# A change to a kernel

A Trainium2 kernel in raw Bass. Each change is traced through the code before it is run; then its result is given, and at the end why.

## The inputs

From the reference program:

~~~python
kernel_name = 'mk_conv_attn_hybrid_d4_conv_nchw512_r4_17e2eb'
~~~

The reference program's inputs, by name, type and shape:

~~~text
x: float32 [2, 128, 32, 32]
L0_conv_bn1_g: float32 [128]
L0_conv_bn1_b: float32 [128]
L0_conv_bn2_g: float32 [128]
L0_conv_bn2_b: float32 [128]
L0_conv_qw: float32 [8, 16, 16]
L0_conv_kw: float32 [8, 16, 16]
L0_conv_vw: float32 [8, 16, 16]
L0_conv_out_w: float32 [128, 128]
L0_conv_out_b: float32 [128]
L0_conv_off_dw_w: float32 [16, 1, 6, 6]
L0_conv_off_dw_b: float32 [16]
L0_conv_off_pw_w: float32 [2, 16]
L0_conv_cpb_w1: float32 [2, 32]
L0_conv_cpb_b1: float32 [32]
L0_conv_cpb_w2: float32 [32, 32]
L0_conv_cpb_b2: float32 [32]
L0_conv_cpb_w3: float32 [32, 1]
L0_conv_cpb_b3: float32 [1]
L0_conv_mlp_w1: float32 [512, 128]
L0_conv_mlp_b1: float32 [512]
L0_conv_mlp_w2: float32 [128, 512]
L0_conv_mlp_b2: float32 [128]
L1_conv_gn_w: float32 [128]
L1_conv_gn_b: float32 [128]
L1_conv_wq: float32 [128, 128]
L1_conv_bq: float32 [128]
L1_conv_wk: float32 [128, 128]
L1_conv_bk: float32 [128]
L1_conv_wv: float32 [128, 128]
L1_conv_bv: float32 [128]
L1_conv_wo: float32 [128, 128]
L1_conv_bo: float32 [128]
L2_attn_W_qkv: float32 [128, 384]
L2_attn_rel_table: float32 [257, 16]
L2_attn_W_out: float32 [128, 128]
L2_attn_b_out: float32 [128]
L2_ffn_W1: float32 [512, 128]
L2_ffn_b1: float32 [512]
L2_ffn_W2: float32 [512, 512]
L2_ffn_b2: float32 [512]
L2_ffn_W3: float32 [128, 512]
L2_ffn_b3: float32 [128]
L3_attn_Wq: float32 [64, 128]
L3_attn_Wk: float32 [64, 128]
L3_attn_Wv: float32 [128, 128]
L3_attn_Wg: float32 [128, 128]
L3_attn_Wgk1: float32 [16, 128]
L3_attn_Wgk2: float32 [64, 16]
L3_attn_bgk2: float32 [64]
L3_attn_g_norm_w: float32 [32]
L3_attn_Wo: float32 [128, 128]
L3_ffn_expert_sel: float32 [32, 128]
L3_ffn_keys: float32 [32, 128, 32]
L3_ffn_values: float32 [32, 32, 128]
~~~

## The kernel

This version passes the check below. Parts that the changes do not touch are left out, as marked.

~~~python
from contextlib import ExitStack
import numpy as np
import concourse.bass as bass
from concourse import mybir
F32 = mybir.dt.float32
I32 = mybir.dt.int32
ALU = mybir.AluOpType
ACT = mybir.ActivationFunctionType
AX = mybir.AxisListType
P = 128
NB = 2
PIX = 1024
T = NB * PIX
CH = 512
# ... lines 15 to 19 left out
        self.nc, self.ctx, self.sems, self.number = nc, ctx, {}, Stage.count
        Stage.count += 1
        ctx.callback(self.leave)
    def sb(self, name, shape, dt=F32):
        return self.ctx.enter_context(self.nc.sbuf_tensor(name, shape, dt))
    def sem(self, name):
        if name not in self.sems:
            self.sems[name] = self.nc.alloc_semaphore("%s_%d" % (name, self.number))
        return self.sems[name]
# ... lines 29 to 45 left out
        self.eng, self.sem, self.n = eng, sem, 0
# ... lines 47 to 59 left out
        self.parts, self.at, self.n = [], {}, 0
# ... lines 61 to 64 left out
        self.at[name] = (self.n, a.shape[0], a.shape[1])
# ... lines 66 to 71 left out
        self.tile, self.at = tile, at
# ... lines 73 to 75 left out
HEADS = 8
DH = 16
HW = 32
HK = 8
KEYS = HK * HK
TAPS = 36
PADW = HW + 2
HID = 32
PAIRS = HEADS // 2
BATCHES = 8
HALF = PIX // 2
# ... lines 87 to 109 left out
    w1 = np.zeros((2, NB, PAIRS, 2, 2, 2, PAIRS, 2, 2, 2, HID), np.float32)
# ... lines 111 to 118 left out
    w3 = np.zeros((4, HID, BATCHES, HID), np.float32)
# ... lines 120 to 152 left out
RING = NB * PAIRS * 4 * P
# ... lines 154 to 171 left out
def place(c):
    return c // 8, c // 4 % 2, c % 4
def rows_sum(pool, A, B, H1R, c):
    n, half, i = place(c)
# ... lines 176 to 178 left out
    n, half, i = place(c)
# ... lines 180 to 191 left out
def l0_prepare(st, block, X, PS, W, first, rest, KM, VM, Q, A, WORK, F, NEGC, negb2, x_in, x_dram):
    sb, sem = st.sb, st.sem
    B, H1R = position_rows(WORK)
    SPARE = WORK[:, 2 * RING:]
    s1 = sb("l0_s1", [P, 1])
    part = lambda at, n: SPARE[:, at:at + n]
    XN = part(0, T)
# ... lines 199 to 202 left out
    ones = sb("l0_ones", [P, P])
    off = sb("l0_off", [P, NB, KEYS])
# ... lines 205 to 228 left out
        pool.memset(ones[:], 1.0).then_inc(sem("ones"), 1)
# ... lines 230 to 264 left out
        dve.wait_ge(sem("tanh"), 1)
# ... lines 266 to 272 left out
        dve.tensor_tensor(spread, bc(px[:], 1, HEADS), bc(W["first"], 2, KEYS), ALU.mult).then_inc(sem("spread"), 1)
# ... lines 274 to 327 left out
        act.activation(V[:], PS[:, ZED, 0:KEYS], ACT.Tanh).then_inc(sem("tanh"), 1)
# ... lines 329 to 334 left out
        act.activation(mag, mag, ACT.Ln, bias=1.0).then_inc(sem("logs"), 1)
# ... lines 336 to 355 left out
        for part in range(2):
# ... lines 357 to 376 left out
        for _ in range(5):
# ... lines 378 to 388 left out
        for _ in range(2):
# ... lines 390 to 394 left out
        pe.wait_ge(sem("off"), 1)
# ... lines 396 to 404 left out
        pe.wait_ge(sem("tanh"), 1)
        pe.wait_ge(sem("ones"), 1)
# ... lines 407 to 460 left out
    sb, sem = st.sb, st.sem
    D = sb("sc_d", [P, NB * PAIRS, HW])
    B, H1R = position_rows(WORK)
    at = lambda k, n: WORK[:, RING + k * 2 * HALF:RING + (k + n) * 2 * HALF]
# ... lines 465 to 635 left out
        sb, sem = st.sb, st.sem
# ... lines 637 to 752 left out
def l0_mlp(nc, X, PS, W, loads):
    with ExitStack() as ctx:
        st = Stage(nc, ctx)
        sb, sem = st.sb, st.sem
        s2 = sb("ml_s2", [P, 1])
        XN = sb("ml_xn", [P, T])
        H = sb("ml_h", [P, 2, 4, CH])
# ... lines 760 to 807 left out
ITILES = PIX // P
# ... lines 809 to 818 left out
def l1_attention(nc, X, PS, W, loads):
    with ExitStack() as ctx:
        st = Stage(nc, ctx)
        sb, sem = st.sb, st.sem
# ... lines 823 to 830 left out
        HF = sb("a1_hf", [P, T])
# ... lines 832 to 840 left out
        O = HF[:].rearrange("p (t c) -> p t c", c=P)
# ... lines 842 to 1013 left out
def layer_norm(nc, name, X, XN, PS, centre, mean, eps, loads=None, table=None):
    with ExitStack() as ctx:
        st = Stage(nc, ctx)
        sb, sem = st.sb, st.sem
# ... lines 1018 to 1079 left out
def l2_attention(nc, XN, PS, W, scratch, loads):
    with ExitStack() as ctx:
        st = Stage(nc, ctx)
        sb, sem = st.sb, st.sem
        Qm = sb("r_q", [P, 2, 2, T])
        K = sb("r_k", [P, 2, NB, KSLOTS, P])
        VA = sb("r_v", [P, NB, ITILES, VROW])
# ... lines 1087 to 1094 left out
        O = XN.rearrange("p (t c) -> p t c", c=P)
# ... lines 1096 to 1101 left out
BLOCKS = ((0, 1, 2, 3, 4, 5, 6, 7), (0, 1, 2, 3, 4, 5, 6, 7), (1, 2, 3, 0, 4, 5, 6, 7), (2, 3, 4, 0, 1, 5, 6, 7),
# ... lines 1103 to 1108 left out
PROJECTED = ("q", "q", "q", "q") + ("d",) * 8 + ("q", "q", "q", "q") + ("d",) * 8 + ("k", "x") * 4 + ("v",) * 4
ON_ACT = [(g - KSLOT0) // 2 % 2 == (g - KSLOT0) % 2 if kind in "kx" else g % 2 == 0
          for KSLOT0 in (24,) for g, kind in enumerate(PROJECTED)]
def l2_project(nc, st, block, PS, W, XN, Qm, K, VA, RD):
    sem = st.sem
    BANKS = 8
# ... lines 1115 to 1120 left out
    index = lambda g: PROJECTED[:g].count(PROJECTED[g])
# ... lines 1122 to 1126 left out
    def _(pe):
        for g, kind in enumerate(PROJECTED):
# ... lines 1129 to 1131 left out
            bank, n = PS[:, g % BANKS], index(g)
# ... lines 1133 to 1163 left out
    def _(act):
        for g, kind in enumerate(PROJECTED):
# ... lines 1166 to 1168 left out
            bank, n = PS[:, g % BANKS], index(g)
# ... lines 1170 to 1176 left out
            elif kind == "k":
                a, b = divmod(n, NB)
                half = 0 if a else 2 * P
# ... lines 1180 to 1191 left out
    def _(dve):
        for g, kind in enumerate(PROJECTED):
# ... lines 1194 to 1196 left out
            bank, n = PS[:, g % BANKS], index(g)
# ... lines 1198 to 1204 left out
            elif kind == "k":
                a, b = divmod(n, NB)
                half = 0 if a else 2 * P
# ... lines 1208 to 1219 left out
    def _(pool):
        pool.memset(RD[:, :, :, ROW - 1:ROW], 0.0).then_inc(sem("tail"), 1)
        pool.memset(VA[:], 0.0).then_inc(sem("va"), 1)
        ones = VA[:, :, :, 0:HEADS * (DH + 1)].rearrange("p b j (h d) -> p (b j) h d", d=DH + 1)[:, :, :, DH:DH + 1]
        pool.wait_ge(sem("va"), 1)
        pool.memset(ones, 1.0).then_inc(sem("va"), 1)
def l2_heads(nc, st, block, PS, W, scratch, Qm, K, VA, RD, band, raw, mx, rden, E, PT, OG, O, loads):
    sem = st.sem
# ... lines 1228 to 1231 left out
    place = lambda s: (s // ITILES, s // ITILES % NB, s % ITILES)
# ... lines 1233 to 1246 left out
    def _(pe):
# ... lines 1248 to 1252 left out
        def scores(s):
# ... lines 1254 to 1257 left out
            for part in range(2):
                for a in range(2):
                    if part == len(RUNS[a][t]):
                        continue
                    r, at = rows(h, a)
                    slot, n = RUNS[a][t][part]
                    col = part and CH - n * P
# ... lines 1265 to 1274 left out
        def back(s):
            i, b, t = place(s)
            for h in range(2):
                at = [BLOCKS[t].index(4 * h + j) for j in range(4)]
# ... lines 1279 to 1325 left out
    def _(act):
# ... lines 1327 to 1332 left out
        def exp(s):
# ... lines 1334 to 1337 left out
            for a in range(2):
                act.activation(E[:, t % 2, a * CH:(a + 1) * CH], PS[:, 2 * (t % 2) + a], ACT.Exp,
                               bias=mx[:, t % 2:t % 2 + 1], scale=-1.0).then_inc(sem("exp"), 1)
        def back_out(s):
# ... lines 1342 to 1345 left out
            act.activation(PT[:, t // GT, 0:4, t % GT], PS[:, 4].rearrange("p (j i) -> p j i", i=P),
                           ACT.Copy).then_inc(sem("pt_act"), 1)
        def group_out(s):
# ... lines 1349 to 1351 left out
            act.activation(OG[:], PS[:, 7], ACT.Copy).then_inc(sem("og"), 1)
# ... lines 1353 to 1362 left out
    def _(dve):
        def top(s):
# ... lines 1365 to 1369 left out
            dve.tensor_reduce(raw[:, one], v[:, lo:hi], AX.X, ALU.min).then_inc(sem("far"), 1)
# ... lines 1371 to 1427 left out
HB = 4
# ... lines 1429 to 1431 left out
DT = 1.0 / (PIX - 1)
CLOSE = 2.0 ** -18
def integration(nodes, times):
# ... lines 1435 to 1442 left out
    for n in range(nodes):
        if n == 0:
            a = lambda v: v[1]
        elif n == 1:
# ... lines 1447 to 1451 left out
def l2f_pack(w):
    p = Pack()
    L = lambda n: w["L2_ffn_" + n]
    p.add("w1", L("W1").T)
    p.add("w2", L("W2").T.reshape(HB, P, HB * P).transpose(1, 0, 2))
    p.add("w3", L("W3").T.reshape(HB, P, P).transpose(1, 0, 2))
    p.add("b1", L("b1").reshape(HB, P).T)
    p.add("b2", L("b2").reshape(HB, P).T)
    p.add("b3", L("b3").reshape(P, 1))
    p.add("b3_row", np.tile(L("b3").reshape(1, P), (NB * NODES, 1)))
# ... lines 1462 to 1464 left out
    p.add("to_nodes", np.tile(nodes, (2, 1)))
    p.add("b2_lift", np.concatenate([np.zeros_like(nodes), row * np.ones((1, NB * NODES), np.float32)]))
    steps = np.tile(integration(NODES, np.arange(PIX) * DT), (NB, 1))
    b2 = np.zeros((32, PIX), np.float32)
    b2[0, :HB * P] = L("b2")
    p.add("to_steps", np.concatenate([steps, b2]))
# ... lines 1471 to 1477 stand in the diff
        N = NB * NODES
        HALF_H = HB * P // 2
        HEAD = sb("g_head", [P, NB])
        X0 = sb("g_x0", [P, NB])
        C = sb("g_centred", [P, NB])
        SQ = sb("g_square", [P, NB])
        R = sb("g_r", [P, NB])
        AO = sb("g_ao", [P, CH])
        YN = sb("g_y", [P, N])
        BASE = sb("g_base", [P, N])
        H1 = sb("g_h1", [P, HB, N])
        H2 = sb("g_h2", [P, HALF_H])
        G = sb("g_g", [P, HB, N])
# ... lines 1491 to 1496 stand in the diff
            link = Chain(dve, sem("dve_chain"))
            dve.wait_ge(sem("heads"), 1)
            dve.tensor_copy(HEAD[:], PS[:, 0, 0:NB * P:P]).then_inc(sem("head_out"), 1)
            dve.wait_ge(sem("x0"), 1)
            dve.scalar_tensor_tensor(X0[:], PS[:, 1, 0:NB], NORM["b_out"], X[:, 0:T:PIX], ALU.add, ALU.add
# ... lines 1502 to 1504 left out
            dve.tensor_tensor(SQ[:], C[:], C[:], ALU.mult).then_inc(sem("square"), 1)
            dve.wait_ge(sem("root"), 1)
            link(dve.tensor_tensor(Y0[:], C[:], R[:], ALU.mult))
            dve.tensor_copy(both(YN[:]), bc(Y0[:], 2, NODES)).then_inc(sem("y"), 1)
            dve.scalar_tensor_tensor(both(BASE[:]), both(W["node_times"]), W["b3"], bc(Y0[:], 2, NODES), ALU.mult, ALU.add
# ... lines 1510 to 1515 stand in the diff
                if g < GUESSES - 1:
                    dve.tensor_tensor(YN[:], PS[:, MOVED, 0:N], BASE[:], ALU.add).then_inc(sem("y"), 1)
                else:
                    dve.tensor_tensor(F[:], PS[0:N, MOVED, 0:P], W["b3_row"], ALU.add).then_inc(sem("f"), 1)
                n = g // 2
# ... lines 1521 to 1523 left out
                else:
                    dve.wait_ge(sem("out"), n + 1)
                    x = X[:, n * CH:(n + 1) * CH]
                    dve.scalar_tensor_tensor(x, PS[:, OUT], NORM["b_out"], x, ALU.add, ALU.add).then_inc(sem("x_out"), 1)
            for n in range(0, NCH, 2):
                dve.wait_ge(sem("steps"), n + 1)
                dve.tensor_scalar(Y[:, n * CH:(n + 1) * CH], PS[:, STEPS[n]], Y0[:, n // 2:n // 2 + 1], None, ALU.add)
        @block.scalar
        def _(act):
            act.wait_ge(sem("var"), 1)
            act.activation(R[:], PS[:, 4, 0:NB], ACT.Ln, bias=NORM["eps"]).then_inc(sem("log"), 1)
# ... lines 1535 to 1537 left out
            for g in range(GUESSES):
                for k in range(HB):
                    act.wait_ge(sem("z1"), g * HB + k + 1)
                    act.activation(H1[:, k], PS[:, FIRST[k], 0:N], ACT.Tanh, bias=W["b1"][:, k:k + 1]
                                   ).then_inc(sem("h1"), 1)
                act.wait_ge(sem("z2"), g + 1)
                act.activation(H2[:], PS[:, 1, 0:HALF_H], ACT.Tanh).then_inc(sem("h2"), 1)
                act.wait_ge(sem("g"), g + 1)
                act.activation(G[:, 2:4].rearrange("p m n -> p (m n)"), PS[:, 4, 0:2 * N], ACT.Copy
# ... lines 1547 to 1551 left out
        def _(pe):
# ... lines 1553 to 1571 left out
            pe.matmul(PS[:, 1, 0:NB], NORM["w_out"], HEAD[:], start=True, stop=True).then_inc(sem("x0"), 1)
            keep_clock()
            pe.wait_ge(sem("x0_out"), 1)
            pe.matmul(PS[:, 3, 0:NB], NORM["centre"], X0[:], start=True, stop=True).then_inc(sem("centred"), 1)
            keep_clock()
            pe.wait_ge(sem("square"), 1)
            pe.matmul(PS[:, 4, 0:NB], NORM["mean"], SQ[:], start=True, stop=True).then_inc(sem("var"), 1)
            keep_clock()
            keep_clock()
            for g in range(GUESSES):
# ... lines 1582 to 1589 left out
                for m in range(HB):
                    pe.wait_ge(sem("h1"), g * HB + m + 1)
                    for h in range(2):
                        c = m * HB * P + h * HALF_H
                        ins = pe.matmul(PS[N * h:N * h + N, 1, 0:HALF_H], H1[:, m], W["w2"][:, c:c + HALF_H], start=False,
                                        stop=(m == HB - 1), tile_position=(0, N * h), skip_group_check=True)
                ins.then_inc(sem("z2"), 1)
                last = g == GUESSES - 1
                pe.wait_ge(sem("h2"), g + 1)
                for j in range(2):
                    for h in range(2):
                        half = slice(N * h, N * h + N)
                        ins = pe.matmul(PS[:, 3 + h, j * N:j * N + N], H2[half, j * P:(j + 1) * P],
                                        W["ident" if last else "to_nodes"][half], start=True, stop=True,
# ... lines 1604 to 1609 left out
                for m in range(HB):
                    pe.wait_ge(sem("g_act" if m // 2 else "g_dve"), g + 1)
                    w3 = W["w3"][:, m * P:(m + 1) * P]
                    if last:
                        ins = pe.matmul(PS[0:N, MOVED, 0:P], G[:, m], w3, start=(m == 0), stop=(m == HB - 1))
                    else:
                        ins = pe.matmul(PS[:, MOVED, 0:N], w3, G[:, m], start=(m == 0), stop=(m == HB - 1))
                ins.then_inc(sem("moved"), 1)
# ... lines 1618 to 1621 left out
            pe.wait_ge(sem("f"), 1)
            for n in range(NCH):
                if STEPS[n] == OUT:
                    pe.wait_ge(sem("x_out"), NCH)
                r, c = n // 2 * NODES, n % 2 * CH
                pe.matmul(PS[:, STEPS[n]], F[r:r + NODES], W["to_steps"][r:r + NODES, c:c + CH], start=True, stop=True,
# ... lines 1628 to 1634 stand in the diff
        Z = sb("s_z", [P, 2, CH])
        KS = sb("s_k", [P, 2, CH])
# ... lines 1637 to 1642 stand in the diff
        gap = sb("s_gap", [P, NB])
        size = sb("s_size", [P, NB, 2])
        limit = sb("s_limit", [P, NB])
# ... lines 1646 to 1665 stand in the diff
            loads(sp)
        @block.tensor
        def _(pe):
# ... lines 1669 to 1712 stand in the diff
                pe.matmul(PS[0:1, 0, 0:1], off[:, 1:2], ones[:, 0:1], start=False, stop=True).then_inc(sem("count"), 1)
                keep_clock(1)
                reg_wait(pe, sem("flag"), sweep + 1, sem("pe_passed"))
                pe.reg_load(end, flag[0:1, 0:1])
        @block.scalar
        def _(act):
# ... lines 1719 to 1732 stand in the diff
                        act.activation(chunk(Y, b, c), chunk(NEW, b, c), ACT.Copy).then_inc(sem("y"), 1)
                reg_wait(act, sem("flag"), sweep + 1, sem("act_passed"))
                act.reg_load(end, flag[0:1, 0:1])
# ... lines 1736 to 1806 stand in the diff
                reg_wait(dve, sem("flag"), sweep + 1, sem("dve_passed"))
                dve.reg_load(end, flag[0:1, 0:1])
def l2_trajectory(nc, X, X2, O, PS, W, NORM, loads):
# ... lines 1810 to 1817 stand in the diff
GC = 16
GLOW = 16
CPT = P // GC
GD = GH * GK
def l3a_pack(w):
    p = Pack()
# ... lines 1824 to 1838 left out
    p.add("hmask", np.kron(np.eye(NB * GH), np.ones((GK, 1))).astype(np.float32))
    p.add("cmask", np.kron(np.eye(CPT), np.ones((GC, 1))).astype(np.float32))
    p.add("causal", np.kron(np.eye(CPT), np.triu(np.ones((GC, GC)))).astype(np.float32))
    return p
def l3_gates(nc, PS, W, XN, QE, KE, KD, V, QM, decay):
    with ExitStack() as ctx:
        st = Stage(nc, ctx)
        sb, sem = st.sb, st.sem
        low = sb("ga_low", [GLOW, T])
# ... lines 1848 to 1858 left out
        def _(pe):
            for k, name in enumerate(("wq", "wk")):
                for h in range(2):
                    for b in range(NB):
                        c = b * PIX + h * CH
                        ins = pe.matmul(PS[GD * b:GD * b + GD, 2 * k + h], W[name], XN[:, c:c + CH], start=True, stop=True,
                                        skip_group_check=True)
                    ins.then_inc(sem("qk"), 1)
            for n in range(NCH):
                pe.matmul(PS[0:GLOW, 4 + n], W["wgk1"], XN[:, n * CH:(n + 1) * CH], start=True,
                          stop=True).then_inc(sem("low"), 1)
            pe.wait_ge(sem("low_out"), NCH)
            for h in range(2):
                for b in range(NB):
                    c = b * PIX + h * CH
                    ins = pe.matmul(PS[GD * b:GD * b + GD, 4 + h], W["wgk2"], low[:, c:c + CH], start=True, stop=True,
                                    skip_group_check=True)
# ... lines 1876 to 1883 left out
        def _(act):
            for n in range(NCH):
                act.wait_ge(sem("low"), n + 1)
                act.activation(low[:, n * CH:(n + 1) * CH], PS[0:GLOW, 4 + n], ACT.Copy).then_inc(sem("low_out"), 1)
# ... lines 1888 to 1890 left out
            act.sem_inc(sem("z"), 1)
            link(act.activation(mag[:], z[:], ACT.Abs))
            link(act.activation(mag[:], mag[:], ACT.Exp, scale=-1.0))
            act.activation(mag[:], mag[:], ACT.Ln, bias=1.0).then_inc(sem("log"), 1)
# ... lines 1895 to 1907 left out
        def _(pool):
            pool.memset(keep[:], 1.0).then_inc(sem("ones"), 1)
            pool.wait_ge(sem("ones"), 1)
# ... lines 1911 to 1915 left out
        def _(dve):
# ... lines 1917 to 1930 left out
            dve.sem_inc(sem("cum"), 1)
            c3 = chunks(cum[:])
            dve.tensor_tensor(chunks(rest[:]), c3[:, :, GC - 1:GC].broadcast_to([P, PIX // GC, GC]), c3,
                              ALU.subtract).then_inc(sem("rest"), 1)
# ... lines 1935 to 1944 left out
def l3_chunks(nc, PS, W, KE, KD, V, QM, decay, OT):
    with ExitStack() as ctx:
        st = Stage(nc, ctx)
        sb, sem = st.sb, st.sem
        KDM = sb("gb_kdm", [P, 2, CPT, P])
        S = sb("gb_s", [P, PIX // GC + 1, P])
# ... lines 1951 to 1953 left out
        def _(dve):
            dve.memset(S[:, 0], 0.0).then_inc(sem("state"), 1)
# ... lines 1956 to 1992 left out
        def _(pe):
# ... lines 1994 to 1997 left out
            def key_values(t):
                pe.wait_ge(sem("kdm"), t + 1)
                pe.wait_ge(sem("state"), t * CPT + 1)
                for j in range(CPT):
                    for b in range(NB):
                        ins = pe.matmul(PS[GD * b:GD * b + GD, 2 + j // 4, (j % 4) * P:(j % 4 + 1) * P],
                                        KDM[:, t % 2, j, GD * b:GD * b + GD], V[:, b, t], start=True, stop=True,
                                        skip_group_check=True)
# ... lines 2006 to 2039 left out
def l3_gated_output(nc, X, PS, W, XN, OT, loads):
    with ExitStack() as ctx:
        st = Stage(nc, ctx)
        sb, sem = st.sb, st.sem
# ... lines 2044 to 2050 left out
        col = lambda n: slice(n * CH, (n + 1) * CH)
# ... lines 2052 to 2091 left out
        sb = lambda name, shape: ctx.enter_context(nc.sbuf_tensor(name, shape, F32))
# ... lines 2093 to 2107 left out
TT = T // P
# ... lines 2109 to 2118 left out
    p.add("index", np.tile(np.arange(EXPERTS, dtype=np.float32), (P, 1)))
    return p
def l3_experts(nc, X, XN, PS, W, out_dram, stored):
    with ExitStack() as ctx:
        st = Stage(nc, ctx)
        sb, sem = st.sb, st.sem
# ... lines 2125 to 2128 left out
        at = sb("ex_at", [P, TT, 8])
# ... lines 2130 to 2139 left out
        def _(pe):
# ... lines 2141 to 2172 left out
            every, low, high = range(NCH), range(2), range(2, NCH)
# ... lines 2174 to 2220 left out
        def _(dve):
# ... lines 2222 to 2230 left out
            index = bc(W["index"], 1, TT)
# ... lines 2232 to 2244 left out
        def _(sp):
            for n in range(NCH):
                sp.wait_ge(sem("added"), n + 1)
                b, half = divmod(n, 2)
# ... lines 2249 to 2252 left out
def build(nc, x_dram, packs, offsets, out_dram):
    with ExitStack() as ctx:
        sb = lambda name, shape: ctx.enter_context(nc.sbuf_tensor(name, shape, F32))
        sem = lambda name: ctx.enter_context(nc.semaphore(name))
        X = sb("residual", [P, T])
        PS = ctx.enter_context(nc.psum_tensor("banks", [P, 8, CH], F32))
# ... lines 2259 to 2265 left out
        with ExitStack() as l0:
# ... lines 2267 to 2275 left out
            with ExitStack() as att:
# ... lines 2277 to 2283 left out
                with ExitStack() as sc:
                    WORK = sc.enter_context(nc.sbuf_tensor("l0_work", [P, 20 * 2 * HALF], F32))
# ... lines 2286 to 2305 left out
        XN = sb("normed", [P, T])
# ... lines 2307 to 2315 left out
        W = pack("l2a", l2a)
        layer_norm(nc, "l2a_norm", X, XN, PS, W["centre"], W["mean"], W["eps"])
        l2_attention(nc, XN, PS, W, scratch, l2f_ready)
        X2 = sb("residual_2", [P, T])
        l2_trajectory(nc, X, X2, XN.rearrange("p (t c) -> p t c", c=P), PS, pack("l2f", l2f), W, l3a_ready)
        X = X2
        W = pack("l3a", shared)
        layer_norm(nc, "l3a_norm", X, XN, PS, W["centre"], W["mean"], W["eps"], send_l3f)
        l3_attention(nc, X, XN, PS, W, l3f_ready)
        W = pack("l3f", l2f)
# ... lines 2326 to 2344 left out
~~~

## The check

Each version is built for the chip and then run in the instruction-level simulator with its race detector on. The run must end, and the outputs must be finite and agree with the reference within bounds. A version can fail by a data race, a semaphore race, a deadlock, NaN or inf, wrong values, a read of memory that it has not written, or a refusal by the build. The simulator fills memory that was never written with NaN and refuses most reads of bytes that still belong to an earlier tile.

## Change 1, to the kernel above

~~~diff
--- before.py
+++ after.py
@@ -1471,7 +1471,7 @@
     p.add("node_times", np.tile(np.tile(x, NB).astype(np.float32), (P, 1)))
     p.add("ident", np.tile(np.eye(NB * NODES, dtype=np.float32), (2, 1)))
     return p
-def l2_guess(nc, X, O, PS, W, NORM, Y0, Y):
+def l2_guess(nc, X, O, PS, W, NORM, Y0, Y, SW):
     with ExitStack() as ctx:
         st = Stage(nc, ctx)
         sb, sem = st.sb, st.sem
@@ -1491,6 +1491,8 @@
         F = sb("g_f", [N, P])
         MOVED, STEPS, FIRST, OUT = 5, (0, 1, 2, 6), (6, 7, 0, 5), 2
         both = lambda v: v.rearrange("p (b n) -> p b n", b=NB)
+        w2 = W["w2"].rearrange("p (m k) -> p m k", m=HB)
+        a11, a12, a21, a22 = (w2[:, 2 * s:2 * s + 2, 2 * r * P:2 * (r + 1) * P] for r in range(2) for s in range(2))
         block = st.block()
         @block.vector
         def _(dve):
@@ -1510,6 +1512,16 @@
                                      ).then_inc(sem("base"), 1)
             dve.wait_ge(sem("base"), 1)
             for g in range(GUESSES):
+                if g == 1:
+                    dve.tensor_tensor(SW[:, 0], a21, a22, ALU.add).then_inc(sem("sw"), 1)
+                elif g == 2:
+                    dve.wait_ge(sem("sw"), 1)
+                    dve.tensor_tensor(SW[:, 1], SW[:, 0], a11, ALU.subtract).then_inc(sem("sw"), 1)
+                elif g == 3:
+                    dve.tensor_tensor(SW[:, 2], a11, a21, ALU.subtract).then_inc(sem("sw"), 1)
+                elif g == 4:
+                    dve.wait_ge(sem("sw"), 2)
+                    dve.tensor_tensor(SW[:, 3], a12, SW[:, 1], ALU.subtract).then_inc(sem("sw"), 1)
                 dve.wait_ge(sem("g"), g + 1)
                 dve.tensor_copy(G[:, 0:2].rearrange("p m n -> p (m n)"), PS[:, 3, 0:2 * N]).then_inc(sem("g_dve"), 1)
                 dve.wait_ge(sem("moved"), g + 1)
@@ -1628,7 +1640,13 @@
                           tile_position=(r, 0)).then_inc(sem("steps"), 1)
             for _ in range(4):
                 keep_clock()
-def l2_sweeps(nc, X, X2, PS, W, Y0, Y, loads):
+def combined(SW, w2, name, k, m):
+    blocks = {"a11": (0, 0), "a12": (0, 1), "a22": (1, 1)}
+    if name in blocks:
+        r, s = blocks[name]
+        return w2[:, 2 * s + m, 2 * r + k]
+    return SW[:, int(name[1]) - 1, m, k * P:(k + 1) * P]
+def l2_sweeps(nc, X, X2, PS, W, Y0, Y, SW, loads):
     with ExitStack() as ctx:
         st = Stage(nc, ctx)
         sb, sem = st.sb, st.sem
@@ -1637,6 +1655,12 @@
         S = sb("s_sum", [P, T])
         H1 = sb("s_h1", [P, 2, HB, CH])
         H2 = sb("s_h2", [P, 2, HB, CH])
+        TS = sb("s_t", [P, 4, 2, CH])
+        U2 = sb("s_u2", [P, 2, CH])
+        U3 = sb("s_u3", [P, 2, CH])
+        C22 = sb("s_c22", [P, 2, CH])
+        C21 = sb("s_c21", [P, 2, CH])
+        C12 = sb("s_c12", [P, 2, CH])
         NEW = sb("s_new", [P, T])
         ones = sb("s_ones", [P, PIX])
         lift = sb("s_lift", [P, 1])
@@ -1646,20 +1670,13 @@
         off = sb("s_off", [P, NB])
         flag = sb("s_flag", [1, 1], I32)
         EV = 4
-        GROUPS = EV * 2 * (2 * HB + 1)
+        STEPS = EV * NB
+        ZS = 2 * (STEPS - NB)
+        w2 = W["w2"].rearrange("p (m k o) -> p m k o", m=HB, k=HB)
+        LAST = ((0, 2, 1, 3), (0, 2, 3, 1))
+        THIRD = (5, 4)
         block = st.block()
-        def schedule():
-            out = []
-            for e in range(EV):
-                for layer in range(3):
-                    for c in range(2):
-                        for k in range(HB if layer < 2 else 1):
-                            out.append((e, layer, c, k))
-            return out
-        GR = schedule()
-        acts = [g for g, x in enumerate(GR) if x[1] < 2]
-        dves = [g for g, x in enumerate(GR) if x[1] == 2]
-        NA, ND = len(acts), len(dves)
+        place = lambda n: (n // NB, n % NB)
         chunk = lambda v, b, c: v[:, b * PIX + c * CH:b * PIX + (c + 1) * CH]
         @block.sync
         def _(sp):
@@ -1669,44 +1686,69 @@
             def keep_clock(n):
                 for _ in range(n):
                     pe.matmul(PS[:, 3], W["w2"][:, 0:P], W["w2"][:, 0:CH], start=True, stop=True)
+            def first(it, sweep, n):
+                e, b = place(n)
+                for c in range(2):
+                    for k in range(HB):
+                        g = c * HB + k
+                        if g >= 4:
+                            pe.wait_ge(sem("h1"), it * 8 + g - 3)
+                        if e == 0:
+                            if c == 0 and k == 0:
+                                pe.wait_ge(sem("y"), sweep * 4 + 1)
+                            x = chunk(Y, b, c)
+                        else:
+                            if k == 0:
+                                pe.wait_ge(sem("z"), sweep * ZS + 2 * (n - 2) + c + 1)
+                            x = Z[:, c]
+                        pe.matmul(PS[:, g % 4], W["w1"][:, k * P:(k + 1) * P], x, start=True, stop=True
+                                  ).then_inc(sem("first"), 1)
+            def product(bank, name, j, b, start=True, stop=True):
+                for m in range(2):
+                    ins = pe.matmul(PS[:, bank], combined(SW, w2, name, j, m), b[:, m], start=start and m == 0,
+                                    stop=stop and m == 1, skip_group_check=True)
+                return ins
+            def second(it, n):
+                pe.wait_ge(sem("h1"), it * 8 + 5)
+                product(0, "a11", 0, H1[:, 0, 0:2])
+                if n:
+                    pe.wait_ge(sem("taken"), it * 2)
+                product(4, "a11", 1, H1[:, 0, 0:2])
+                for j in range(2):
+                    x, y, v, z = range(4 * j, 4 * j + 4)
+                    if j == 0:
+                        pe.wait_ge(sem("t"), it * 4 + 2)
+                    product(y, "s2", j, TS[:, 1]).then_inc(sem("p6"), 1)
+                    if j == 0:
+                        pe.wait_ge(sem("t"), it * 4 + 4)
+                    product(v, "s3", j, TS[:, 2]).then_inc(sem("p7"), 1)
+                    product(z, "s1", j, TS[:, 0]).then_inc(sem("p5"), 1)
+                    pe.wait_ge(sem("u2"), it * 2 + j + 1)
+                    product(x, "a12", j, H1[:, 0, 2:4], start=False).then_inc(sem("p2"), 1)
+                    pe.wait_ge(sem("u3"), it * 2 + j + 1)
+                    product(v, "a22", j, TS[:, 3], start=False).then_inc(sem("p4"), 1)
+                    pe.wait_ge(sem("c22"), it * 2 + j + 1)
+                    product(z, "s4", j, H1[:, 1, 2:4], start=False).then_inc(sem("p3"), 1)
+            def third(it, n):
+                pe.wait_ge(sem("u2"), it * 2 + 2)
+                pe.wait_ge(sem("h2"), it * 8 + 4)
+                for c in range(2):
+                    for i, m in enumerate(LAST[c]):
+                        if i >= 2:
+                            pe.wait_ge(sem("h2"), it * 8 + (6 + c if i == 2 else 7 + c))
+                        ins = pe.matmul(PS[:, THIRD[c]], W["w3"][:, m * P:(m + 1) * P], H2[:, c, m], start=(i == 0),
+                                        stop=(i == HB - 1))
+                    ins.then_inc(sem("third"), 1)
             end = pe.alloc_register("pe_end")
             pe.reg_mov(end, STEPS_N)
             with pe.Fori(0, end) as sweep:
-                with pe.Fori(0, NB) as b:
-                    it = sweep * 2 + b
-                    for g, (e, layer, c, k) in enumerate(GR):
-                        if g >= 8:
-                            before = g - 8
-                            if before in acts:
-                                pe.wait_ge(sem("tanh"), it * NA + acts.index(before) + 1)
-                            else:
-                                pe.wait_ge(sem("taken"), it * ND + dves.index(before) + 1)
-                        elif g == 0:
-                            pe.wait_ge(sem("free"), it + 1)
-                        bank = PS[:, g % 8]
-                        if layer == 0:
-                            if e == 0:
-                                if c == 0 and k == 0:
-                                    pe.wait_ge(sem("y"), sweep * 4 + 1)
-                                x = Y[:, bass.ds(b * PIX + c * CH, CH)]
-                            else:
-                                if k == 0:
-                                    pe.wait_ge(sem("z"), (it * (EV - 1) + e - 1) * 2 + c + 1)
-                                x = Z[:, c]
-                            pe.matmul(bank, W["w1"][:, k * P:(k + 1) * P], x, start=True, stop=True).then_inc(sem("filled"), 1)
-                        elif layer == 1:
-                            if k == 0:
-                                pe.wait_ge(sem("tanh"), it * NA + (e * 2 * 2 + c) * HB + HB)
-                            for m in range(HB):
-                                col = (m * HB + k) * P
-                                ins = pe.matmul(bank, W["w2"][:, col:col + P], H1[:, c, m], start=(m == 0), stop=(m == HB - 1))
-                            ins.then_inc(sem("filled"), 1)
-                        else:
-                            pe.wait_ge(sem("tanh"), it * NA + ((e * 2 + 1) * 2 + c) * HB + HB)
-                            for m in range(HB):
-                                ins = pe.matmul(bank, W["w3"][:, m * P:(m + 1) * P], H2[:, c, m], start=(m == 0),
-                                                stop=(m == HB - 1))
-                            ins.then_inc(sem("filled"), 1)
+                for n in range(STEPS):
+                    it = sweep * STEPS + n
+                    first(it, sweep, n)
+                    if n:
+                        third(it - 1, n - 1)
+                    second(it, n)
+                third(it, n)
                 keep_clock(4)
                 reg_wait(pe, sem("off"), sweep + 1, sem("pe_passed"))
                 pe.matmul(PS[0:1, 0, 0:1], off[:, 0:1], ones[:, 0:1], start=True, stop=False)
@@ -1719,14 +1761,24 @@
             end = act.alloc_register("act_end")
             act.reg_mov(end, STEPS_N)
             with act.Fori(0, end) as sweep:
-                with act.Fori(0, NB) as b:
-                    it = sweep * 2 + b
-                    for g in acts:
-                        e, layer, c, k = GR[g]
-                        act.wait_ge(sem("filled"), it * GROUPS + g + 1)
-                        H = H1 if layer == 0 else H2
-                        bias = W["b1" if layer == 0 else "b2"][:, k:k + 1]
-                        act.activation(H[:, c, k], PS[:, g % 8], ACT.Tanh, bias=bias).then_inc(sem("tanh"), 1)
+                for n in range(STEPS):
+                    it = sweep * STEPS + n
+                    for c in range(2):
+                        for k in range(HB):
+                            g = c * HB + k
+                            act.wait_ge(sem("first"), it * 8 + g + 1)
+                            act.activation(H1[:, c, k], PS[:, g % 4], ACT.Tanh, bias=W["b1"][:, k:k + 1]
+                                           ).then_inc(sem("h1"), 1)
+                    for j in range(2):
+                        low, high = W["b2"][:, j:j + 1], W["b2"][:, 2 + j:3 + j]
+                        act.wait_ge(sem("c22"), it * 2 + j + 1)
+                        act.activation(H2[:, 1, 2 + j], C22[:, j], ACT.Tanh, bias=high).then_inc(sem("h2"), 1)
+                        act.wait_ge(sem("p2"), it * 2 + j + 1)
+                        act.activation(H2[:, 0, j], PS[:, 4 * j], ACT.Tanh, bias=low).then_inc(sem("h2"), 1)
+                        act.wait_ge(sem("c21"), it * 2 + j + 1)
+                        act.activation(H2[:, 0, 2 + j], C21[:, j], ACT.Tanh, bias=high).then_inc(sem("h2"), 1)
+                        act.wait_ge(sem("c12"), it * 2 + j + 1)
+                        act.activation(H2[:, 1, j], C12[:, j], ACT.Tanh, bias=low).then_inc(sem("h2"), 1)
                 for b in range(NB):
                     for c in range(2):
                         act.wait_ge(sem("moved"), sweep * 4 + 2 * b + c + 1)
@@ -1736,71 +1788,127 @@
             act.preload_act_table_set(LOG_EXP)
         @block.vector
         def _(dve):
+            def differences(it):
+                b11, b21, b12, b22 = H1[:, 0, 0:2], H1[:, 0, 2:4], H1[:, 1, 0:2], H1[:, 1, 2:4]
+                dve.wait_ge(sem("h1"), it * 8 + 6)
+                dve.tensor_tensor(TS[:, 0], b12, b11, ALU.subtract).then_inc(sem("t"), 1)
+                dve.wait_ge(sem("h1"), it * 8 + 8)
+                dve.wait_ge(sem("t"), it * 4 + 1)
+                dve.tensor_tensor(TS[:, 1], b22, TS[:, 0], ALU.subtract).then_inc(sem("t"), 1)
+                dve.tensor_tensor(TS[:, 2], b22, b12, ALU.subtract).then_inc(sem("t"), 1)
+                dve.wait_ge(sem("t"), it * 4 + 2)
+                dve.tensor_tensor(TS[:, 3], b21, TS[:, 1], ALU.subtract).then_inc(sem("t"), 1)
+            def slope(it, sweep, n, c):
+                e, b = place(n)
+                s, y, bank = chunk(S, b, c), chunk(Y, b, c), PS[:, THIRD[c]]
+                dve.wait_ge(sem("third"), it * 2 + c + 1)
+                if e == EV - 1:
+                    dve.scalar_tensor_tensor(s, bank, DT / 6.0, s, ALU.mult, ALU.add).then_inc(sem("taken"), 1)
+                    return
+                dve.tensor_scalar(KS[:, c], bank, W["b3"], None, ALU.add).then_inc(sem("k"), 1)
+                dve.wait_ge(sem("k"), sweep * ZS + 2 * n + c + 1)
+                dve.scalar_tensor_tensor(Z[:, c], KS[:, c], DT / 2.0 if e < 2 else DT, y, ALU.mult, ALU.add
+                                         ).then_inc(sem("z"), 1)
+                if e == 0:
+                    dve.tensor_scalar(s, KS[:, c], DT / 6.0, lift[:], ALU.mult, ALU.add).then_inc(sem("taken"), 1)
+                else:
+                    dve.scalar_tensor_tensor(s, KS[:, c], DT / 3.0, s, ALU.mult, ALU.add).then_inc(sem("taken"), 1)
+            def early_sums(it, j):
+                x, y, v, z = range(4 * j, 4 * j + 4)
+                dve.wait_ge(sem("p6"), it * 2 + j + 1)
+                dve.tensor_tensor(U2[:, j], PS[:, x], PS[:, y], ALU.add).then_inc(sem("u2"), 1)
+                dve.wait_ge(sem("p7"), it * 2 + j + 1)
+                dve.wait_ge(sem("u2"), it * 2 + j + 1)
+                dve.tensor_tensor(U3[:, j], PS[:, v], U2[:, j], ALU.add).then_inc(sem("u3"), 1)
+                dve.wait_ge(sem("p5"), it * 2 + j + 1)
+                dve.wait_ge(sem("u3"), it * 2 + j + 1)
+                dve.tensor_tensor(C22[:, j], PS[:, z], U3[:, j], ALU.add).then_inc(sem("c22"), 1)
+            def late_sums(it, j):
+                v, z = 4 * j + 2, 4 * j + 3
+                dve.wait_ge(sem("p4"), it * 2 + j + 1)
+                dve.tensor_tensor(C21[:, j], PS[:, v], U3[:, j], ALU.add).then_inc(sem("c21"), 1)
+                dve.wait_ge(sem("p3"), it * 2 + j + 1)
+                dve.tensor_tensor(C12[:, j], PS[:, z], U2[:, j], ALU.add).then_inc(sem("c12"), 1)
+            def walk(sweep, b, c):
+                at = sweep * 4 + 2 * b + c + 1
+                s, new = chunk(S, b, c), chunk(NEW, b, c)
+                if c == 0:
+                    dve.tensor_copy(new[:, 0:1], Y0[:, b:b + 1])
+                else:
+                    dve.wait_ge(sem("new"), at - 1)
+                first = b * PIX + c * CH + 1
+                n = CH - c
+                before = Y0[:, b:b + 1] if c == 0 else NEW[:, first - 1:first]
+                dve.wait_ge(sem("taken"), sweep * 2 * STEPS + 2 * (STEPS - NB + b) + c + 1)
+                dve.tensor_tensor_scan(NEW[:, first:first + n], ones[:, 0:n], s[:, 0:n], before, ALU.mult, ALU.add
+                                       ).then_inc(sem("new"), 1)
+            def differ(sweep, b, c):
+                at = sweep * 4 + 2 * b + c + 1
+                s = chunk(S, b, c)
+                dve.wait_ge(sem("new"), at)
+                dve.tensor_tensor(s, chunk(NEW, b, c), chunk(Y, b, c), ALU.subtract).then_inc(sem("moved"), 1)
+            def gap_part(sweep, b):
+                s = chunk(S, b, 0)
+                dve.wait_ge(sem("moved"), sweep * 4 + 2 * b + 1)
+                dve.tensor_reduce(s[:, CH - 1:CH], s, AX.X, ALU.max, apply_absolute_value=True).then_inc(sem("part"), 1)
+            def gap_whole(sweep, b):
+                at = b * PIX + CH - 1
+                dve.wait_ge(sem("moved"), sweep * 4 + 2 * b + 2)
+                dve.wait_ge(sem("part"), sweep * NB + b + 1)
+                dve.tensor_reduce(gap[:, b:b + 1], S[:, at:at + CH + 1], AX.X, ALU.max, apply_absolute_value=True)
+            def sizes(b, half):
+                return dve.tensor_reduce(size[:, b, half:half + 1], chunk(NEW, b, half), AX.X, ALU.max,
+                                         apply_absolute_value=True)
+            def verdict(sweep, b):
+                dve.wait_ge(sem("size"), sweep * NB + b + 1)
+                dve.tensor_scalar(limit[:, b:b + 1], size[:, b, 0:1], size[:, b, 1:2], 1.0, ALU.max, ALU.add
+                                  ).then_inc(sem("limit"), 1)
+                dve.wait_ge(sem("limit"), sweep * NB + b + 1)
+                return dve.scalar_tensor_tensor(off[:, b:b + 1], limit[:, b:b + 1], CLOSE, gap[:, b:b + 1], ALU.mult,
+                                                ALU.is_lt)
             end = dve.alloc_register("dve_end")
             dve.reg_mov(end, STEPS_N)
             dve.tensor_scalar(lift[:], W["b3"], DT / 6.0, None, ALU.mult).then_inc(sem("lift"), 1)
             dve.wait_ge(sem("lift"), 1)
             dve.memset(ones[:], 1.0)
             dve.sem_inc(sem("y"), 1)
-            dve.sem_inc(sem("free"), 1)
             with dve.Fori(0, end) as sweep:
-                for b in range(NB):
-                    it = sweep * 2 + b
-                    for d, g in enumerate(dves):
-                        e, _, c, _ = GR[g]
-                        at = it * 2 + c + 1
-                        dve.wait_ge(sem("filled"), it * GROUPS + g + 1)
-                        s, y, new = chunk(S, b, c), chunk(Y, b, c), chunk(NEW, b, c)
-                        if e < EV - 1:
-                            dve.tensor_scalar(KS[:, c], PS[:, g % 8], W["b3"], None, ALU.add).then_inc(sem("k"), 1)
-                            dve.wait_ge(sem("k"), (it * (EV - 1) + e) * 2 + c + 1)
-                            dve.scalar_tensor_tensor(Z[:, c], KS[:, c], DT / 2.0 if e < 2 else DT, y, ALU.mult,
-                                                     ALU.add).then_inc(sem("z"), 1)
-                            if e == 0:
-                                dve.tensor_scalar(s, KS[:, c], DT / 6.0, lift[:], ALU.mult, ALU.add
-                                                  ).then_inc(sem("taken"), 1)
-                            else:
-                                dve.scalar_tensor_tensor(s, KS[:, c], DT / 3.0, s, ALU.mult, ALU.add
-                                                         ).then_inc(sem("taken"), 1)
-                            dve.wait_ge(sem("taken"), it * ND + d + 1)
-                        else:
-                            dve.scalar_tensor_tensor(s, PS[:, g % 8], DT / 6.0, s, ALU.mult, ALU.add
-                                                     ).then_inc(sem("taken"), 1)
-                            dve.wait_ge(sem("taken"), it * ND + d + 1)
-                            if c == 0:
-                                dve.tensor_copy(new[:, 0:1], Y0[:, b:b + 1])
-                            else:
-                                dve.sem_inc(sem("free"), 1)
-                            first = b * PIX + c * CH + 1
-                            n = CH - c
-                            before = Y0[:, b:b + 1] if c == 0 else NEW[:, first - 1:first]
-                            dve.tensor_tensor_scan(NEW[:, first:first + n], ones[:, 0:n], s[:, 0:n], before, ALU.mult,
-                                                   ALU.add).then_inc(sem("new"), 1)
-                            dve.wait_ge(sem("new"), at)
-                            dve.tensor_tensor(s, new, y, ALU.subtract).then_inc(sem("moved"), 1)
-                            dve.wait_ge(sem("moved"), at)
-                            if c == 0:
-                                dve.tensor_reduce(s[:, CH - 1:CH], s, AX.X, ALU.max, apply_absolute_value=True
-                                                  ).then_inc(sem("part"), 1)
-                            else:
-                                dve.wait_ge(sem("part"), it + 1)
-                                dve.tensor_reduce(gap[:, b:b + 1], S[:, first - 2:first - 1 + CH], AX.X, ALU.max,
-                                                  apply_absolute_value=True)
-                                for half in range(2):
-                                    ins = dve.tensor_reduce(size[:, b, half:half + 1], chunk(NEW, b, half), AX.X, ALU.max,
-                                                            apply_absolute_value=True)
-                                ins.then_inc(sem("size"), 1)
-                    dve.wait_ge(sem("size"), it + 1)
-                    dve.tensor_scalar(limit[:, b:b + 1], size[:, b, 0:1], size[:, b, 1:2], 1.0, ALU.max, ALU.add
-                                      ).then_inc(sem("limit"), 1)
-                    dve.wait_ge(sem("limit"), it + 1)
-                    ins = dve.scalar_tensor_tensor(off[:, b:b + 1], limit[:, b:b + 1], CLOSE, gap[:, b:b + 1], ALU.mult,
-                                                   ALU.is_lt)
-                    if b == 0:
-                        dve.tensor_tensor(X2[:, 0:PIX], X[:, 0:PIX], NEW[:, 0:PIX], ALU.add)
-                    else:
-                        ins.then_inc(sem("off"), 1)
-                        dve.tensor_tensor(chunk(X2, b, 0), chunk(X, b, 0), chunk(NEW, b, 0), ALU.add)
+                for n in range(STEPS):
+                    it = sweep * STEPS + n
+                    differences(it)
+                    if n:
+                        slope(it - 1, sweep, n - 1, 0)
+                        slope(it - 1, sweep, n - 1, 1)
+                    if n < STEPS - 1:
+                        for j in range(2):
+                            early_sums(it, j)
+                            late_sums(it, j)
+                early_sums(it, 0)
+                walk(sweep, 0, 0)
+                late_sums(it, 0)
+                early_sums(it, 1)
+                differ(sweep, 0, 0)
+                walk(sweep, 0, 1)
+                late_sums(it, 1)
+                differ(sweep, 0, 1)
+                gap_part(sweep, 0)
+                gap_whole(sweep, 0)
+                sizes(0, 0)
+                sizes(0, 1).then_inc(sem("size"), 1)
+                slope(it, sweep, n, 0)
+                walk(sweep, 1, 0)
+                verdict(sweep, 0)
+                slope(it, sweep, n, 1)
+                walk(sweep, 1, 1)
+                differ(sweep, 1, 0)
+                gap_part(sweep, 1)
+                differ(sweep, 1, 1)
+                gap_whole(sweep, 1)
+                sizes(1, 0)
+                sizes(1, 1).then_inc(sem("size"), 1)
+                verdict(sweep, 1).then_inc(sem("off"), 1)
+                dve.tensor_tensor(X2[:, 0:PIX], X[:, 0:PIX], NEW[:, 0:PIX], ALU.add)
+                dve.tensor_tensor(chunk(X2, 1, 0), chunk(X, 1, 0), chunk(NEW, 1, 0), ALU.add)
                 dve.wait_ge(sem("count"), sweep + 1)
                 dve.tensor_scalar(flag[:], PS[0:1, 0, 0:1], 0.5, float(STEPS_N), ALU.is_gt, ALU.mult).then_inc(sem("flag"), 1)
                 dve.tensor_tensor(chunk(X2, 1, 1), chunk(X, 1, 1), chunk(NEW, 1, 1), ALU.add)
@@ -1810,8 +1918,9 @@
     with ExitStack() as ctx:
         Y0 = ctx.enter_context(nc.sbuf_tensor("t_y0", [P, NB], F32))
         Y = ctx.enter_context(nc.sbuf_tensor("t_y", [P, T], F32))
-        l2_guess(nc, X, O, PS, W, NORM, Y0, Y)
-        l2_sweeps(nc, X, X2, PS, W, Y0, Y, loads)
+        SW = ctx.enter_context(nc.sbuf_tensor("t_sw", [P, 4, 2, 2 * P], F32))
+        l2_guess(nc, X, O, PS, W, NORM, Y0, Y, SW)
+        l2_sweeps(nc, X, X2, PS, W, Y0, Y, SW, loads)
 GH = 4
 GK = 16
 GV = 32
~~~

### Trace

1. The hunks in order.
- `l2_guess`: new argument `SW`, and views `w2`, `a11, a12, a21, a22`.
- `l2_guess` DVE loop: at g = 1..4 it writes `SW[:, 0..3]`, semaphore `sw`.
- `combined` is new and picks a 128x128 block of `w2` or `SW`.
- `l2_sweeps` buffers: `TS` (16 KiB a partition), `U2`, `U3`, `C22`, `C21`, `C12` (4 KiB each). Constants are STEPS = 8, ZS = 12, `LAST`, `THIRD = (5, 4)`. `schedule` and its lists go.
- PE: `first` on banks 0-3, `second` on banks 0-7, `third` on banks 5 and 4. Semaphores are first, y, h1, t, p2..p7, u2, u3, c22, h2, third, taken, z.
- ACT: the new tanh order; H2 reads C22, bank 4j, C21, C12.
- DVE: `differences`, `slope`, `early_sums`, `late_sums`, `walk`, `differ`, `gap_*`, `sizes`, `verdict`. The waits on `filled`, `tanh`, `free` go with their increments.
- `l2_trajectory` allocates `SW` (8 KiB).

2. The weight sums. `a11..a22` run r outer and s inner, with s the contraction half and r the output half. `SW` gets S1 = A21+A22, S2 = S1-A11, S3 = A11-A21, S4 = A12-S2. S2 reads `SW[:, 0]` after `wait_ge(sem("sw"), 1)`, and S4 reads `SW[:, 1]` after `wait_ge(sem("sw"), 2)`. All increments come from DVE, in order. `combined` indexes `w2[:, 2*s+m, 2*r+k]`, the same orientation. Whether GUESSES exceeds 4 is in left-out lines. Growth in the sweep stage is 16+20+8 = 44 KiB; the full total cannot be formed from the printed lines.

3. `first` against ACT, step n. Banks g % 4. For g = 4..7, `pe.wait_ge(sem("h1"), it * 8 + g - 3)` at g = 4 waits it*8+1, which is the tanh that read bank 0 for g = 0. Those four close. H1 may be rewritten: `first` follows the previous `second` on PE, which starts and completes matmuls in program order, and that `second` waited `t` at it*4+4, after DVE's reads of H1.

4. `first`, g = 0..3: who read banks 0-3 in step n-1?
- After `second` wrote them, bank 1 was read by U2, bank 2 by U3 and C21, bank 3 by C22 and C12, all on DVE.
- PE's last wait in `second(it-1)` is `c22 >= (it-1)*2+2`. DVE issues `late_sums(it-1, 0)` before `early_sums(it-1, 1)`, and the Trainium skill gives the DVE queue as strict FIFO. Banks 1, 2 and 3 close.
- Bank 0 has one more reader, on ACT: `act.activation(H2[:, 0, j], PS[:, 4 * j], ...)` with j = 0, which raises h2 to (it-1)*8+2.

5. Does anything order that ACT read before the next write of bank 0? Take sweep 0, n = 1.
- `first(1, 0, 1)` has e = 0, b = 1; at c = 0, k = 0 it waits `y >= 1`, met since before the loop. It then issues `pe.matmul(PS[:, 0], ...)` with start=True.
- PE waits between the p2 increment of step 0 and this matmul: u3 >= 1, c22 >= 1, u2 >= 2, u3 >= 2, c22 >= 2. All come from DVE.
- DVE waits on the way to c22 = 2: p6, p7, p5, p4, p3 from PE and t, u2, u3 from itself, none from ACT after h1 = 8.
- PE's only h2 wait is in `third`, and `third(it - 1, n - 1)` is called after `first(it, sweep, n)`.
- No path leads from h2 = 2 to the matmul on bank 0.

6. Middle trip, n = 4 (e = 2). `first` waits `z >= 2*2+1 = 5`, raised by `slope` for step 2. DVE runs that inside iteration 3, after `differences(3)` and before `early_sums(3, 0)`. It precedes step 3's p2, so it cannot cover ACT's read of bank 0 in step 3. The last trip, n = 7, waits z >= 11, from step 5, with the same result. Only n = 0 is covered, by `y` (step 0 of a later sweep) or by the earlier stage. The bank 0 access is unordered on 7 of 8 steps. The distance is about fourteen matmuls, so the clash may not occur in time, but no semaphore orders it.

7. The same question for bank 4. `third` with c = 1 writes it after h2 >= base+7. ACT's order is C22, bank 0, C21, C12, C22, bank 4 (sixth), C21, C12, so 7 covers the bank 4 read. Bank 5 is covered by `u2 >= it*2+2`. `second` writes 4-7 after `taken >= it*2`, which follows the previous `late_sums`. These close.

8. Buffer reuse. C22/C21/C12 are rewritten in step it after p5, p4, p3 of it, behind `third(it-1)`, which waited h2 to all 8. H2 is rewritten after c22 of it, likewise behind `third(it-1)`. Z is rewritten after `third(it-1)`, issued after `first(it)` read it. TS is rewritten after h1 of it, behind `second(it-1)`. All close.

9. The algebra. T1 = B12-B11, T2 = B22-T1, T3 = B22-B12, and TS[3] = B21-T2, so P4 carries a plus sign. Correct results are C11 = P1+P2, C22 = P1+P6+P7+P5, C12 = P1+P6+P5+P3, C21 = P1+P6+P7+P4.
- Bank z: P5, then P3 added with `start=False`. C12 = z + U2 = P5+P3+P1+P6, correct.
- Bank v: P7, then `product(v, "a22", j, TS[:, 3], start=False)` adds P4 onto P7, since the written bits are set. `C21[:, j] = PS[:, v] + U3[:, j]`, and U3 already holds P7. The sum is P1+P6+2*P7+P4.

10. Could the extra P7 be harmless? P7 = (A11-A21)(B22-B12) is a product of weight differences and activation differences, of the size of the layer's own output. It enters `H2[:, 0, 2+j]`, half the hidden units of every c = 0 chunk, on every slope. The trajectory would settle on a different equation, with finite but wrong values.

11. Deadlock and counts. z rises 12 a sweep = ZS. taken rises 16, and the last `walk` waits sweep*16+2*7+2 = 16. new and moved rise 4, size and limit 2, y 4. `walk(0, 0)` waits taken at 2*6+1 = 13, made by `slope` of step 6 in iteration 7. PE's `second` at n = 7 waits taken 14 before bank 4, and DVE ran those slopes before `early_sums`, so no cycle forms. `gap_whole` reads S from CH-1 to 2*CH, written by `gap_part` and `differ`, both waited.

12. Weighing. Two faults stand: PE's write of bank 0 in `first` has nothing ordering it after ACT's tanh of bank 0, first at sweep 0, n = 1; and C21 counts P7 twice. The ordering fault is met during the run, while the wrong values show only in the final comparison. The forecast is a data race on PSUM bank 0, with wrong values as the alternative should the detector judge by actual timing.

Verdict before the run: it fails with a data race (chance of passing: 3 in 100).

### Result

The version was refused by the build.

~~~text
AssertionError: tensor_tensor: in0 and in1 cannot both be in PSUM; an instruction reads at most one non-scalar input from PSUM (copy one to SBUF first)
  line 1923, in l2_trajectory: l2_sweeps(nc, X, X2, PS, W, Y0, Y, SW, loads)
  line 1789, in l2_sweeps: @block.vector
  line 1884, in _: early_sums(it, j)
  line 1819, in early_sums: dve.tensor_tensor(U2[:, j], PS[:, x], PS[:, y], ALU.add).then_inc(sem("u2"), 1)
~~~

## Trying a fix

The build refuses line 1819 in `early_sums`: `PS[:, x]` and `PS[:, y]` are both PSUM tensor inputs of one `tensor_tensor`, and an instruction may take one. The change set this off by keeping P1 and P6 in separate banks. P1 must stay alone for P2, so the repair copies P1 into `U2` and adds P6 there, after a wait of its own. The other printed sums read one bank each. Two further faults found by the trace lie behind the refusal. Steps 4 to 6: nothing orders ACT's read of bank 0 before `first` rewrites it, which needs h2 at `(it - 1) * 8 + 2`. Steps 9 and 10: bank v holds P7 + P4, so C21 must add `U2`, not `U3`.

~~~diff
--- before.py
+++ after.py
@@ -1694,4 +1694,6 @@
                         if g >= 4:
                             pe.wait_ge(sem("h1"), it * 8 + g - 3)
+                        elif g == 0 and n:
+                            pe.wait_ge(sem("h2"), it * 8 - 6)
                         if e == 0:
                             if c == 0 and k == 0:
@@ -1817,5 +1819,7 @@
                 x, y, v, z = range(4 * j, 4 * j + 4)
                 dve.wait_ge(sem("p6"), it * 2 + j + 1)
-                dve.tensor_tensor(U2[:, j], PS[:, x], PS[:, y], ALU.add).then_inc(sem("u2"), 1)
+                dve.tensor_copy(U2[:, j], PS[:, x]).then_inc(sem("p1_out"), 1)
+                dve.wait_ge(sem("p1_out"), it * 2 + j + 1)
+                dve.tensor_tensor(U2[:, j], PS[:, y], U2[:, j], ALU.add).then_inc(sem("u2"), 1)
                 dve.wait_ge(sem("p7"), it * 2 + j + 1)
                 dve.wait_ge(sem("u2"), it * 2 + j + 1)
@@ -1827,5 +1831,5 @@
                 v, z = 4 * j + 2, 4 * j + 3
                 dve.wait_ge(sem("p4"), it * 2 + j + 1)
-                dve.tensor_tensor(C21[:, j], PS[:, v], U3[:, j], ALU.add).then_inc(sem("c21"), 1)
+                dve.tensor_tensor(C21[:, j], PS[:, v], U2[:, j], ALU.add).then_inc(sem("c21"), 1)
                 dve.wait_ge(sem("p3"), it * 2 + j + 1)
                 dve.tensor_tensor(C12[:, j], PS[:, z], U2[:, j], ALU.add).then_inc(sem("c12"), 1)
~~~

Each sum now reads one bank. `p6` follows P1 on PE, so the copy finds both products complete, and `p1_out` rises twice a step. The h2 wait closes bank 0 without a cycle: ACT needs only `c22` and `p2` of the step before, already on their way. C21 becomes P1+P6+P7+P4. The stage's buffers were allocated before the refusal, so space is no worry. What remains is an ordering or rounding slip not yet reached, and `GUESSES`, likely above 4. Chance of passing: 82 in 100.

The patched version passed the check.

The build accepts the sum and the run shows neither a race nor wrong values; the patched version was not run on a chip. `GUESSES` above 4 was a guess at left-out lines, now borne out. The illegal pair is cured. The patch adds one copy and one wait to each `U2` sum; the copy waits for `p6`, as the refused sum did. The h2 wait and the C21 sum ran together, so neither is proven alone.

## Why change 1 failed

The rule is the one-input limit that the Trainium skill's PSUM page gives for VectorE: at most one tensor input of an instruction may come from PSUM, and per-partition pointer scalars do not count. Before the change, in `l2_sweeps`, PE summed each contraction inside one bank, and DVE took single banks, as in `dve.tensor_scalar(KS[:, c], PS[:, g % 8], W["b3"], None, ALU.add)`. No DVE instruction there took two tensor inputs from PSUM.

On a chip. The build refuses this version, so no program exists and nothing reaches a chip.

The trace in hindsight. Step 9 used the sums for algebra, and steps 4 and 7 for bank reuse. No step tested the operands of the `U2` sum for legality: two addends in PSUM were taken as acceptable. The two `PS` arguments beside the PSUM page's one-input rule show an illegal pair before any run; that the build refuses it is what the message adds. Step 12 then ranked only runtime faults, although a build refusal comes first, so its forecast of a data race is false.

The two named faults are real in the printed code, but the failing version never ran, so neither was seen. The patched version has neither: `first` waits for `h2` at `it * 8 - 6` before bank 0, and `C21` adds `U2`. Step 4 closed banks 2 and 3 on PE's `c22` wait and DVE order; the patched version adds no wait there, and the check accepts it. Step 6's "about fourteen matmuls" is sixteen: two products, then six, at two matmuls each.

To carry over. When a change adds VectorE instructions with two tensor inputs, list the memory of both inputs of each before tracing semaphores: a pair both in PSUM, from one bank or from two, breaks the limit, and here the build refused it.
